# A change to a kernel

A Trainium2 kernel in raw Bass. Each change is traced through the code before it is run; then its result is given, and at the end why.

## The inputs

From the reference program:

~~~python
kernel_name = 'mk_seq_preln_d1_jaxref_r8_d914cf'
_drawn_inputs = setup_inputs
def setup_inputs(seed: int=0):
    np.random.seed(seed)
    _w = jnp.asarray
    def _L0_attn_setup():
        import jax, jax.numpy as jnp
        import numpy as np
        N_HEADS = 16
        HEAD_DIM = 64
        DIM = 128
        BATCH = 2
        SEQ = 256
        key = jax.random.key(seed)
        ks = jax.random.split(key, 6)
        hd = N_HEADS * HEAD_DIM
        scale_in = 1.0 / np.sqrt(DIM)
        scale_out = 1.0 / np.sqrt(hd)
        return {'x': jax.random.normal(ks[0], (BATCH, SEQ, DIM), dtype=jnp.float32), 'Wq': jax.random.normal(ks[1], (DIM, hd), dtype=jnp.float32) * scale_in, 'Wk': jax.random.normal(ks[2], (DIM, hd), dtype=jnp.float32) * scale_in, 'Wv': jax.random.normal(ks[3], (DIM, hd), dtype=jnp.float32) * scale_in, 'Wo': jax.random.normal(ks[4], (hd, DIM), dtype=jnp.float32) * scale_out, 'bo': jnp.zeros((DIM,), dtype=jnp.float32)}
    _L0_attn_in = _L0_attn_setup()
    def _L0_ffn_setup():
        import jax, jax.numpy as jnp
        import numpy as np
        NUM_EXPERTS = 160
        TOP_K = 8
        ROUTED_SCALE = 2.5
        HIDDEN = 128
        INTER = 64
        key = jax.random.key(seed)
        ks = jax.random.split(key, 7)
        B, S = (1, 256)
        return {'hidden_states': jax.random.normal(ks[0], (B, S, HIDDEN), dtype=jnp.float32), 'router_w': jax.random.normal(ks[1], (NUM_EXPERTS, HIDDEN), dtype=jnp.float32) * 0.02, 'expert_bias': jnp.zeros((NUM_EXPERTS,), dtype=jnp.float32), 'w_gate': jax.random.normal(ks[2], (NUM_EXPERTS, INTER, HIDDEN), dtype=jnp.float32) * 0.02, 'w_down': jax.random.normal(ks[3], (NUM_EXPERTS, HIDDEN, INTER), dtype=jnp.float32) * 0.02, 'w_gate_shared': jax.random.normal(ks[4], (INTER, HIDDEN), dtype=jnp.float32) * 0.02, 'w_down_shared': jax.random.normal(ks[5], (HIDDEN, INTER), dtype=jnp.float32) * 0.02}
    _L0_ffn_in = _L0_ffn_setup()
    _d = {'L0_attn_x': _L0_attn_in['x'], 'L0_attn_Wq': _L0_attn_in['Wq'], 'L0_attn_Wk': _L0_attn_in['Wk'], 'L0_attn_Wv': _L0_attn_in['Wv'], 'L0_attn_Wo': _L0_attn_in['Wo'], 'L0_attn_bo': _L0_attn_in['bo'], 'L0_ffn_router_w': _L0_ffn_in['router_w'], 'L0_ffn_expert_bias': _L0_ffn_in['expert_bias'], 'L0_ffn_w_gate': _L0_ffn_in['w_gate'], 'L0_ffn_w_down': _L0_ffn_in['w_down'], 'L0_ffn_w_gate_shared': _L0_ffn_in['w_gate_shared'], 'L0_ffn_w_down_shared': _L0_ffn_in['w_down_shared']}
    _x0 = _d['L0_attn_x']
    _d['L0_attn_x'] = jax.random.normal(jax.random.fold_in(jax.random.key(seed), 1), (16, 256, 128), dtype=_x0.dtype)
    del _x0
    return _d
def setup_inputs(seed=0):
    import zlib
    import numpy as np
    out = dict(_drawn_inputs(seed))
    spreads = {'L0_attn_bo': (0.0, 0.1), 'L0_ffn_expert_bias': (0.0, 0.578)}
    factors = {'L0_ffn_router_w': 3.685,
     'L0_ffn_w_gate': 3.522,
     'L0_ffn_w_down': 3.508,
     'L0_ffn_w_gate_shared': 3.117,
     'L0_ffn_w_down_shared': 3.07}
    for name, (base, spread) in spreads.items():
        noise = np.random.default_rng([zlib.crc32(name.encode()), seed]).standard_normal(out[name].shape)
        drawn = base * np.exp(spread * noise) if base else spread * noise
        out[name] = jnp.asarray(drawn.astype(out[name].dtype))
    for name, factor in factors.items():
        out[name] = (out[name] * factor).astype(out[name].dtype)
    return out
~~~

## The kernel

This version passes the check below. Parts that the changes do not touch are left out, as marked.

~~~python
import concourse.bass as bass
from concourse import mybir
from contextlib import ExitStack
F32 = mybir.dt.float32
F32R = mybir.dt.float32r
BF16 = mybir.dt.bfloat16
I32 = mybir.dt.int32
U32 = mybir.dt.uint32
ALU = mybir.AluOpType
ACT = mybir.ActivationFunctionType
AX = mybir.AxisListType
P = 128
B, SEQ, D = 16, 256, 128
H, DH = 16, 64
G = H // 2
T = B * SEQ
NT = T // P
TB = SEQ // P
E, INTER, TOPK = 160, 64, 8
ROUTED_SCALE = 2.5
EPS = 1e-5
NSTEP = B * G
NBLK = T * TOPK // P + E
GB = 4
RING = 4
YR = 4
E_EARLY = 90
SEQ_BLK = SEQ * TOPK // P
COMBINE_FROM = 14
WARM = 16
NGRP = NBLK // GB
BC = -(-NBLK // P)
TURNS = NGRP // RING
assert NGRP % RING == 0 and (TURNS - COMBINE_FROM) % YR == 0 and NT % YR == 0
assert RING * COMBINE_FROM >= (E + SEQ_BLK) // GB + RING
SCAT = [3, 4, 3, 3, 3]
SCAT_G = 6
assert sum(SCAT) == TB * TOPK
def build(nc, x, wqT, wkT, wv, wo, bo, rwT, ebias, wgd, wgsT, wdsT, out):
    slot_x = nc.dram_tensor("slot_x", [NBLK * P, D], F32).ap()
    block_y = nc.dram_tensor("block_y", [NBLK * P, D], F32).ap()
    with ExitStack() as ctx:
        def sb(name, shape, dt=F32, at=ctx):
            return at.enter_context(nc.sbuf_tensor(name, shape, dt))
        def sem(name):
            return ctx.enter_context(nc.semaphore(name))
        def wait(eng, s, value):
            if not isinstance(value, int) or value > 0:
                eng.wait_ge(s, value)
        held = {}
        def wait_apart(eng, s, value):
            if isinstance(value, int):
                wait(eng, s, value)
            else:
                eng.reg_mov(held[eng], value)
                eng.wait_ge(consts, 5)
                eng.wait_ge(s, held[eng])
        x_res = sb("x_res", [P, NT + TB, D])
        wE_res = sb("wE_res", [P, NT, TOPK])
        pos_u = sb("pos_u", [P, NT, TOPK], U32)
        ident = sb("ident", [P, P])
        ones_bf = sb("ones_bf", [P, P], BF16)
        tri = sb("tri", [P, P], BF16)
        mask_sum = sb("mask_sum", [P, E], BF16)
        blk_e = sb("blk_e", [P, BC])
        wgs_sb = sb("wgs_sb", [D, INTER])
        wds_sb = sb("wds_sb", [INTER, D])
        actx = ExitStack()
        with actx:
            def sa(name, shape, dt=F32):
                return sb(name, shape, dt, actx)
            xn2T_res = sa("xn2T_res", [P, T])
            rw_sb = sa("rw_sb", [D, E])
            eb_sb = sa("eb_sb", [P, TB, E])
# ... lines 75 to 111 left out
            part_sum = sa("part_sum", [P, E], BF16)
            top_s = sa("top_s", [P, TB, TOPK])
            top_w = sa("top_w", [P, TB, TOPK])
            top_i = sa("top_i", [P, TB, TOPK], U32)
            slot_m = sa("slot_m", [P, TB, E])
            slot8 = sa("slot8", [P, TB, TOPK])
            slot_u = sa("slot_u", [P, TB, TOPK], U32)
            e_of = sa("e_of", [P, TB, TOPK], U32)
            eq = sa("eq", [P, TB, TOPK, TOPK])
            eqw = sa("eqw", [P, TB, TOPK, TOPK])
            w_e = sa("w_e", [P, TB, TOPK])
            wsum = sa("wsum", [P, TB])
            wsc = sa("wsc", [P, TB])
            winv = sa("winv", [P, TB])
            m_hi = sa("m_hi", [D, H, D], F32R)
            m_lo = sa("m_lo", [D, H, D], F32R)
            wv_hi = sa("wv_hi", [D, H * DH], F32R)
            wv_lo = sa("wv_lo", [D, H * DH], F32R)
            wo_sb = sa("wo_sb", [P, G, D])
            bo_sb = sa("bo_sb", [P, TB, D])
            xn1 = sa("xn1", [P, TB, D])
            xnT_hi = sa("xnT_hi", [D, SEQ], F32R)
            xnT_lo = sa("xnT_lo", [D, SEQ], F32R)
            key_hi = sa("key_hi", [D, SEQ], F32R)
            key_lo = sa("key_lo", [D, SEQ], F32R)
            y_hi = sa("y_hi", [D, 2, 2, SEQ], F32R)
            y_lo = sa("y_lo", [D, 2, 2, SEQ], F32R)
            v_sb = sa("v_sb", [P, 2, TB, 2, P])
            p_sb = sa("p_sb", [P, 2, 2, TB, SEQ])
            pT_sb = sa("pT_sb", [P, 2, 2, TB, SEQ])
            oT_sb = sa("oT_sb", [P, 2, SEQ])
            negmax = sa("negmax", [P, 2, 2, TB])
            rowsum = sa("rowsum", [P, 2, 2, TB])
            rinv = sa("rinv", [P, 2, 2, TB])
            st1 = sa("st1", [P, TB, 6])
            mv1 = sa("mv1", [P, TB, 2])
            ve1 = sa("ve1", [P, TB])
            rs1 = sa("rs1", [P, TB])
            zero = sa("zero", [P, 1024])
            wqT_sb = sa("wqT_sb", [P, G, D])
            wkT_sb = sa("wkT_sb", [P, G, D])
            wv_sb = sa("wv_sb", [D, H * DH])
        yg = sb("yg", [P, YR, TOPK, D])
        blk_i = sb("blk_i", [P, NBLK], I32)
        xb = sb("xb", [P, RING, GB, D])
        xbT = sb("xbT", [D, 2, GB, P])
        y_b = sb("y_b", [P, 2, GB, D])
        acc = sb("acc", [P, YR, D])
        tok_idx = sb("tok_idx", [P, YR, TOPK], U32)
        h_b = sb("h_b", [P, 2, GB // 2, P])
        w_b = sb("w_b", [P, RING, GB, INTER + D])
        hs = sb("hs", [INTER, 2, 4 * P])
        w_all = sb("w_all", [P, E, INTER + D])
        def bank(name, n=1, c=ctx):
            return c.enter_context(nc.psum_tensor(name, [P, n, 512], F32))
        psS = bank("psS", 2)
        psT = bank("psT", 2)
        psY = bank("psY")
        psVM = bank("psVM")
        psO = bank("psO")
        psA = bank("psA")
        consts = sem("consts")
        s = {}
        for name in """x0_in x_in w0_in w1_in w2_in c_in we_in zfill yfill m_ps w_hi_ok w_lo_ok
                ln1_st ln1_ag ln1_ve ln1_rs ln1_xn xt_ps xt_hi xt_lo key_ok
                y_ps_q yh_ok yl_ok v_ps v_ok s_ps nm_ok p_ok ri_ok pn_ok pna_ok t_ps pt0_ok pt1_ok o_ps ot_ok ao_ps
                xb_ok x1_ok ln2_st ln2_ag ln2_ve ln2_rs ln2_xn x2t_ps x2t_ok x2r_ok lg_ps z_ok ez_ok den_ok
                pr_ok top_ok rep_ok mask_ok rk_ps rk_cp sum_ok sm_ok s8_ok su_ok xs_ok eo_ok ti_ok eq_ok eqw_ok
                ws_ok wc_ok wi_ok wn_ok we_ok wr_ok scat
                b_ps b_dve b_pool tab_ok nbi_ok nbs_ok new_ok scan_ok fn_ok of_ok sh_ok by_ok bs_ok sf_ok off_ok s1_ok mv_ok st_ok le_ok fr_ok fx_ok
                be_ok pu_ok
                w_cp xt2_ps xt2_ok g_ps h_ok y_ps y_ok
                idx_cp sh_ps hs_ok sho_ps shared_ok yw_ok ys_ok acc_ok""".split():
            s[name] = sem(name)
        ld = [sem(f"load{i}") for i in range(RING)]
        sty = [sem(f"store_y{i}") for i in range(2)]
        gat = [sem(f"gather{i}") for i in range(YR)]
        sto = [sem(f"store_out{i}") for i in range(YR)]
        def experts_of(eng, n):
            _, chosen = nc.values_load_multi_w_load_instructions(
                blk_i[0:1, bass.ds(n * GB, GB)], [eng.engine], min_val=0, max_val=E - 1,
                skip_runtime_bounds_check_because="the table holds min(expert, E - 1) of experts from 0")
            return chosen
        def live(b, g, lag, last=NSTEP):
            return not isinstance(b, int) or 0 <= G * b + g - lag < last
        def seq(b, lag):
            return not isinstance(b, int) or 0 <= b - lag < B
        def sequences(eng, body):
            body(0)
            body(1)
            body(2)
            with eng.Fori(3, B) as b:
                body(b)
            body(B)
            body(B + 1)
            body(B + 2)
        def heads(m, k):
            return m[:, k // 2 * 8 + k % 2:k // 2 * 8 + 8:2, :]
        def probs_transposed(eng, copy, h, g, u):
            wait(eng, s["t_ps"], 2 * u + h + 1)
            wait(eng, s["o_ps"], u - 1)
            copy(pT_sb[:, (g - 2) % 2, h].rearrange("p a t -> p (a t)"), psT[:, h, :]).then_inc(s[f"pt{h}_ok"], 1)
        block = ctx.enter_context(nc.Block())
        @block.sync
        def _(sp):
            xv = x.rearrange("b s d -> (b s) d").rearrange("(n p) d -> p n d", p=P)
            sp.dma_start(x_res[:, 0:TB, :], xv[:, 0:TB, :]).then_inc(s["x0_in"], 16)
            sp.dma_start(wqT_sb[:], wqT.rearrange("(g p) d -> p g d", p=P)).then_inc(s["w0_in"], 16)
            sp.dma_start(wkT_sb[:], wkT.rearrange("(g p) d -> p g d", p=P)).then_inc(s["w1_in"], 16)
            sp.dma_start(wv_sb[:], wv).then_inc(s["w2_in"], 16)
            sp.dma_start(x_res[:, TB:NT, :], xv[:, TB:NT, :]).then_inc(s["x_in"], 16)
            sp.dma_start(wo_sb[:], wo.rearrange("(g p) n -> p g n", p=P)).then_inc(s["c_in"], 16)
            sp.dma_start(rw_sb[:], rwT).then_inc(s["c_in"], 16)
            for i in range(TB):
                sp.dma_start(bo_sb[:, i, :], bo.partition_broadcast(P)).then_inc(s["c_in"], 16)
                sp.dma_start(eb_sb[:, i, :], ebias.partition_broadcast(P)).then_inc(s["c_in"], 16)
            sp.dma_start(wgs_sb[:], wgsT).then_inc(s["c_in"], 16)
            sp.dma_start(wds_sb[:], wdsT).then_inc(s["c_in"], 16)
            sp.wait_ge(consts, 5)
            for rows, filled in ((slot_x, "zfill"), (block_y, "yfill")):
                zv = rows.rearrange("(p k) d -> p (k d)", p=P).rearrange("p (c n) -> p c n", n=1024)
                nz = zv.shape[1]
                if filled == "yfill":
                    sp.wait_ge(s["zfill"], 16 * 4)
                for i in range(4):
                    sp.dma_start(zv[:, i * (nz // 4):(i + 1) * (nz // 4), :],
                                 zero[:, :].unsqueeze(1).broadcast_to([P, nz // 4, 1024])).then_inc(s[filled], 16)
            sp.wait_ge(s["w_lo_ok"], 5)
            sp.wait_ge(s["m_ps"], 1)
            sp.wait_ge(s["zfill"], 16 * 4)
            sp.wait_ge(s["yfill"], 16 * 4)
            sp.dma_start(w_all[:, E_EARLY:E], wgd[:, E_EARLY:E]).then_inc(s["we_in"], 16)
            sp.wait_ge(s["ao_ps"], NSTEP)
            sp.wait_ge(s["x1_ok"], B)
            sp.wait_ge(s["xb_ok"], B)
            sp.dma_start(w_all[:, 0:E_EARLY], wgd[:, 0:E_EARLY]).then_inc(s["we_in"], 16)
            sp.wait_ge(s["wr_ok"], B)
            sp.wait_ge(s["be_ok"], B)
            sp.wait_ge(s["x2r_ok"], B)
            sp.wait_ge(s["scat"], 16 * NT * TOPK)
            xv = slot_x.rearrange("(n b p) d -> n p b d", b=GB, p=P)
            def load_group(it, r, first):
                n = RING * it + r
                if not first:
                    sp.wait_ge(s["xt2_ps"], n - RING + 1)
                sp.dma_start(xb[:, r], xv[bass.ds(n, 1)].rearrange("o p b d -> (o p) b d")).then_inc(ld[r], 16)
            ov = out.rearrange("b s d -> (b s) d").rearrange("(n p) d -> n p d", p=P)
            def store_out(n, r):
                sp.wait_ge(s["acc_ok"], n + 1)
                sp.dma_start(ov[bass.ds(n, 1)].rearrange("o p d -> (o p) d"), acc[:, r, :]).then_inc(sto[r], 16)
            for r in range(RING):
                load_group(0, r, True)
            with sp.Fori(1, COMBINE_FROM) as it:
                for r in range(RING):
                    load_group(it, r, False)
            def turns(q, first):
                for k in range(YR):
                    for r in range(RING):
                        load_group(YR * q + (COMBINE_FROM + k), r, False)
                    if not first or k > 0:
                        store_out(YR * q + (k - 1), (k - 1) % YR)
            turns(0, True)
            with sp.Fori(1, (TURNS - COMBINE_FROM) // YR) as q:
                turns(q, False)
            store_out(TURNS - COMBINE_FROM - 1, YR - 1)
            with sp.Fori((TURNS - COMBINE_FROM) // YR, NT // YR) as q:
                for k in range(YR):
                    store_out(YR * q + k, k)
            for r in range(YR):
                sp.wait_ge(sto[r], 16 * (NT // YR))
        @block.tensor
        def _(pe):
            def split_product(dst, wsl, xsl, last):
                for n, (a, c) in enumerate(((0, 0), (0, 1), (1, 0))):
                    m = pe.matmul(dst, wsl[a], xsl[c], start=(n == 0), stop=(n == 2))
                if last is not None:
                    m.then_inc(last, 1)
            def body(b):
                for g in range(G):
# ... lines 291 to 302 left out
                    if live(b, g, 0):
# ... lines 304 to 307 left out
                        for h in range(2):
                            split_product(psY[:, 0, h * SEQ:(h + 1) * SEQ], (m_hi[:, 2 * g + h, :], m_lo[:, 2 * g + h, :]),
                                          (xnT_hi[:], xnT_lo[:]), s["y_ps_q"] if h == 1 else None)
                    if g == G - 1 and live(b, g, 0):
                        values_read(b, g)
                        if seq(b, 1):
                            wait(pe, s["z_ok"], b)
                        input_transpose(b + 1)
                    if live(b, g, 3):
# ... lines 317 to 325 left out
                        m.then_inc(s["o_ps"], 1)
                    if g % 2 == 0 and live(b, g, 0):
                        values(b, g)
                    if live(b, g, 2):
# ... lines 330 to 340 left out
                    if live(b, g, 4):
# ... lines 342 to 346 left out
                        for i in range(TB):
                            m = pe.matmul(psA[:, 0, i * P:(i + 1) * P], oT_sb[:, (g - 4) % 2, i * P:(i + 1) * P],
                                          wo_sb[:, gp, :], start=(gp == 0 and i == 0), stop=(gp == G - 1),
                                          skip_group_check=True)
                        m.then_inc(s["ao_ps"], 1)
                    if g == 1 and seq(b, 2):
                        values_read(b, g)
                        wait(pe, s["mask_ok"], b - 1)
                        wait(pe, s["sum_ok"], b - 1)
                        ranks(b)
                    if g == 5 and seq(b, 1):
                        values_read(b, g)
                        wait(pe, s["ln2_xn"], TB * b)
                        for i in range(TB):
                            m = pe.transpose(psVM[:, 0, i * P:(i + 1) * P], xn2[:, i, :], ident[:])
                        m.then_inc(s["x2t_ps"], 1)
                    if g == 6 and seq(b, 1):
                        values_read(b, g)
                        wait(pe, s["x2t_ok"], b)
                        for i in range(TB):
                            m = pe.matmul(psVM[:, 0, i * E:(i + 1) * E], xn2T[:, i * P:(i + 1) * P], rw_sb[:],
                                          start=True, stop=True)
                        m.then_inc(s["lg_ps"], 1)
            def values(b, g):
                wait(pe, s["v_ok"], G // 2 * b + g // 2)
                if g == 2 and seq(b, 2):
                    wait(pe, s["rk_cp"], b - 1)
                if g == 6 and seq(b, 1):
                    wait(pe, s["x2t_ok"], b)
                for i in range(TB):
                    r = slice(i * P, (i + 1) * P)
                    c = slice(g * P, (g + 2) * P)
                    split_product(psVM[:, 0, i * 2 * P:(i + 1) * 2 * P], (xnT_hi[:, r], xnT_lo[:, r]),
                                  (wv_hi[:, c], wv_lo[:, c]), s["v_ps"] if i == TB - 1 else None)
            def values_read(b, g):
                if live(b, 0, 0):
                    wait(pe, s["v_ok"], G // 2 * b + g // 2 + 1)
            def ranks(b):
                for i in range(TB):
                    o = psVM[:, 0, i * E:(i + 1) * E]
                    pe.matmul(o, tri[:], mask[:, i, :], start=True, stop=False)
                    for j in range(i):
                        pe.matmul(o, ones_bf[:], mask[:, j, :], start=False, stop=False)
                    pe.matmul(o, ones_bf[:], mask_sum[:], start=False, stop=True)
                o = psVM[:, 0, TB * E:(TB + 1) * E]
                pe.matmul(o, ones_bf[:], mask_sum[:], start=True, stop=False)
                for j in range(TB):
                    m = pe.matmul(o, ones_bf[:], mask[:, j, :], start=False, stop=(j == TB - 1))
                m.then_inc(s["rk_ps"], 1)
            def input_transpose(b):
                wait(pe, s["ln1_xn"], TB * (b + 1))
                for i in range(TB):
                    m = pe.transpose(psVM[:, 0, i * P:(i + 1) * P], xn1[:, i, :], ident[:])
                m.then_inc(s["xt_ps"], 1)
            pe.wait_ge(consts, 5)
            input_transpose(0)
            pe.wait_ge(s["w0_in"], 16)
            pe.wait_ge(s["w1_in"], 16)
            for g in range(G):
                for h in range(2):
                    r = slice(h * DH, (h + 1) * DH)
                    m = pe.matmul((psS, psT)[g // 4][:, h, g % 4 * D:(g % 4 + 1) * D], wqT_sb[r, g, :], wkT_sb[r, g, :],
                                  start=True, stop=True)
            m.then_inc(s["m_ps"], 1)
            pe.wait_ge(s["w_hi_ok"], 5)
            pe.wait_ge(s["w_lo_ok"], 5)
            pe.wait_ge(s["c_in"], 16 * (4 + 2 * TB))
            sequences(pe, body)
            pe.wait_ge(s["x2r_ok"], B)
# ... lines 416 to 419 left out
            def shared(n, r, first):
                if not first:
                    pe.wait_ge(s["hs_ok"], n - 1)
                pe.matmul((psO, psA)[r][0:INTER, 0, :], wgs_sb[:], xn2T_res[:, bass.ds(n * 4 * P, 4 * P)],
                          start=True, stop=True).then_inc(s["sh_ps"], 1)
                pe.wait_ge(s["hs_ok"], n + 1)
                if not first:
                    pe.wait_ge(s["shared_ok"], n - 1)
                for i in range(4):
                    m = pe.matmul(psT[:, r, i * P:(i + 1) * P], hs[:, r, i * P:(i + 1) * P], wds_sb[:], start=True, stop=True)
                m.then_inc(s["sho_ps"], 1)
# ... lines 431 to 441 left out
            m.then_inc(s["b_ps"], 1)
            pe.wait_ge(s["shared_ok"], NT // 4)
            for _ in range(WARM):
                pe.matmul(psS[:, 0, :], ident[:], xn2T_res[:, 0:4 * P], start=True, stop=True)
            pe.wait_ge(s["tab_ok"], 1)
            pe.wait_ge(s["shared_ok"], NT // 4)
            def transposes(it, r, n):
                par = r % 2
                pe.wait_ge(ld[r], 16 * (it + 1))
                wait(pe, s["xt2_ok"], n - 1)
                for i in range(GB):
                    m = pe.transpose(psT[:, par, i * P:(i + 1) * P], xb[:, r, i, :], ident[:])
                m.then_inc(s["xt2_ps"], 1)
            def gates(r, n):
                par = r % 2
                pe.wait_ge(s["xt2_ok"], n + 1)
                pe.wait_ge(s["w_cp"], n + 1)
                wait(pe, s["h_ok"], n - 1)
                for i in range(GB):
                    half = slice(i % 2 * INTER, (i % 2 + 1) * INTER)
                    m = pe.matmul(psS[half, par, i // 2 * P:(i // 2 + 1) * P], w_b[:, r, i, 0:INTER], xbT[:, par, i, :],
                                  start=True, stop=True)
                m.then_inc(s["g_ps"], 1)
            def downs(r, n):
                par = r % 2
                ps = ((psY, psVM), (psO, psA))[par]
                pe.wait_ge(s["h_ok"], n + 1)
                wait(pe, s["y_ok"], n - 1)
                for i in range(GB):
                    half = slice(i % 2 * INTER, (i % 2 + 1) * INTER)
                    m = pe.matmul(ps[i % 2][:, 0, i // 2 * P:(i // 2 + 1) * P], h_b[half, par, i // 2, :], w_b[half, r, i, INTER:],
                                  start=True, stop=True)
                m.then_inc(s["y_ps"], 1)
            def experts(it, first):
                for r in range(RING):
                    n = RING * it + r
                    transposes(it, r, n)
                    if not (first and r < 1):
                        gates((r - 1) % RING, n - 1)
                    if not (first and r < 2):
                        downs((r - 2) % RING, n - 2)
# ... lines 483 to 489 left out
        def _(act):
            act.wait_ge(s["w2_in"], 16)
            act.copy(wv_hi[:], wv_sb[:]).then_inc(s["w_hi_ok"], 1)
            act.wait_ge(s["m_ps"], 1)
            for k in range(4):
                act.activation(heads(m_hi, k), (psS, psT)[k // 2][:, k % 2, :].rearrange("p (g d) -> p g d", g=4),
                               ACT.Copy, scale=DH ** -0.5).then_inc(s["w_hi_ok"], 1)
            def body(b):
                for g in range(G):
                    step = G * b + g
                    if live(b, g, 0):
                        wait(act, s["y_ps_q"], step + 1)
                        wait(act, s["s_ps"], 2 * (step - 1))
                        act.copy(y_hi[:, g % 2].rearrange("p a t -> p (a t)"), psY[:, 0, :]).then_inc(s["yh_ok"], 1)
                    if g == 0 and live(b, g, 0):
                        wait(act, s["s_ps"], 2 * step)
                        wait(act, s["xt_hi"], b + 1)
# ... lines 507 to 509 left out
                    if live(b, g, 1):
# ... lines 511 to 513 left out
                        for h in range(2):
                            wait(act, s["nm_ok"], 2 * u + h + 1)
                            for qt in range(TB):
                                act.activation(p_sb[:, (g - 1) % 2, h, qt, :], psS[:, h, qt * SEQ:(qt + 1) * SEQ], ACT.Exp,
                                               bias=negmax[:, (g - 1) % 2, h, qt:qt + 1], scale=1.0,
                                               accum_out=rowsum[:, (g - 1) % 2, h, qt:qt + 1]).then_inc(s["p_ok"], 1)
                    if g % 2 == 0 and live(b, g, 0):
                        wait(act, s["v_ps"], G // 2 * b + g // 2 + 1)
                        wait(act, s["o_ps"], step - 2)
# ... lines 523 to 526 left out
                    if live(b, g, 1):
# ... lines 528 to 530 left out
                        act.activation(pq, pq, ACT.Copy, scale=rinv[:, (g - 1) % 2, 1, 1:2]).then_inc(s["pna_ok"], 1)
                    if g == 7 and seq(b, 1):
                        wait(act, s["z_ok"], b)
                        wait(act, s["den_ok"], b - 1)
                        act.activation(ez_sb[:], z_sb[:], ACT.Exp, scale=-1.0).then_inc(s["ez_ok"], 1)
                        wait(act, s["x2t_ok"], b)
                        act.copy(xn2T_res[:, bass.ds((b - 1) * SEQ, SEQ)], xn2T[:]).then_inc(s["x2r_ok"], 1)
            sequences(act, body)
            act.wait_ge(s["x2r_ok"], B)
            def shared(n, r, first):
                act.wait_ge(s["sh_ps"], n + 1)
                if not first:
                    act.wait_ge(s["sho_ps"], n - 1)
                act.activation(hs[:, r, :], (psO, psA)[r][0:INTER, 0, :], ACT.Silu).then_inc(s["hs_ok"], 1)
            for n in range(2):
                shared(n, n, True)
            with act.Fori(1, NT // 8) as it:
                for r in range(2):
                    shared(2 * it + r, r, False)
            act.wait_ge(s["sho_ps"], NT // 4)
            def evac(r, n):
                par = r % 2
                act.wait_ge(s["xt2_ps"], n + 1)
                wait(act, s["g_ps"], n - 1)
                act.copy(xbT[:, par].rearrange("p a t -> p (a t)"), psT[:, par, :]).then_inc(s["xt2_ok"], 1)
            def silu(r, n):
                par = r % 2
                act.wait_ge(s["g_ps"], n + 1)
                wait(act, s["y_ps"], n - 1)
                act.activation(h_b[:, par].rearrange("p k t -> p (k t)"), psS[:, par, 0:GB // 2 * P],
                               ACT.Silu).then_inc(s["h_ok"], 1)
            def outputs(r, n, first):
                par = r % 2
                act.wait_ge(s["y_ps"], n + 1)
                if not first:
                    act.wait_ge(sty[par], 8 * (n - par))
                for k in range(2):
                    m = act.copy(y_b[:, par, k::2, :], ((psY, psVM), (psO, psA))[par][k][:, 0, 0:GB // 2 * P].rearrange("p (a d) -> p a d", d=D))
                m.then_inc(s["y_ok"], 1)
            act.wait_ge(s["yfill"], 16 * 4)
            def store_y(r, n):
                par = r % 2
                act.wait_ge(s["y_ok"], n + 1)
                act.dma_start(block_y.rearrange("(n b p) d -> n p b d", b=GB, p=P)[bass.ds(n, 1)].rearrange("o p b d -> (o p) b d"),
                              y_b[:, par]).then_inc(sty[par], 16)
            def experts(it, first):
                for r in range(RING):
                    n = RING * it + r
                    evac(r, n)
                    if not (first and r < 3):
                        store_y((r - 3) % RING, n - 3)
                    if not (first and r < 1):
                        silu((r - 1) % RING, n - 1)
                    if not (first and r < 2):
                        outputs((r - 2) % RING, n - 2, first)
            experts(0, True)
            with act.Fori(1, NGRP // RING) as it:
                experts(it, False)
            silu(RING - 1, NGRP - 1)
            store_y(RING - 3, NGRP - 3)
            for k in (2, 1):
                outputs(RING - k, NGRP - k, False)
                store_y(RING - k, NGRP - k)
            for par in range(2):
                act.wait_ge(sty[par], 8 * NGRP)
        @block.gpsimd
        def _(pool):
# ... lines 598 to 602 left out
            pool.memset(half[:], -0.5).then_inc(consts, 1)
            pool.memset(zero[:], 0.0).then_inc(consts, 1)
            pool.memset(ones_bf[:], 1.0).then_inc(consts, 1)
            pool.memset(x_res[:, NT:NT + TB, :], 0.0).then_inc(consts, 1)
            pool.wait_ge(consts, 5)
            pool.wait_ge(s["ln1_ve"], 1)
# ... lines 609 to 613 left out
            pool.memset(ones_row[:], 1.0).then_inc(s["b_pool"], 1)
            pool.memset(mask_sum[:], 0.0).then_inc(s["sum_ok"], 1)
            pool.wait_ge(s["b_pool"], 8)
            pool.affine_select(out=tri[:], in_=tri[:], compare_op=ALU.is_ge, fill=1.0, base=0,
                               pattern=[[-1, P]], channel_multiplier=1).then_inc(s["b_pool"], 1)
            pool.iota(blk_num_i[:], pattern=[[P, BC]], base=0, channel_multiplier=1).then_inc(s["b_pool"], 1)
            def body(b):
                for g in range(G):
                    step = G * b + g
                    if g == 4 and seq(b, 1):
                        wait(pool, s["ln2_ve"], b)
                        pool.tensor_tensor(rs2[:], ve2[:], half[:], ALU.pow).then_inc(s["ln2_rs"], 1)
                    if g == 5 and (not isinstance(b, int) or b < B):
                        wait(pool, s["ln1_ve"], b + 2)
                        pool.tensor_tensor(rs1[:], ve1[:], half[:], ALU.pow).then_inc(s["ln1_rs"], 1)
                    if live(b, g, 1):
                        u = step - 1
                        wait_apart(pool, s["ri_ok"], u + 1)
                        for k in range(3):
                            pq = p_sb[:, (g - 1) % 2, k // 2, k % 2, :]
                            pool.tensor_scalar(pq, pq, rinv[:, (g - 1) % 2, k // 2, k % 2:k % 2 + 1], 1.0, ALU.mult,
                                               ALU.mult).then_inc(s["pn_ok"], 1)
                    if g == 2 and live(b, g, 0):
                        if isinstance(b, int) and b == 0:
                            pool.wait_ge(s["c_in"], 16 * (4 + 2 * TB))
                        wait(pool, s["ln1_xn"], TB * (b + 1))
                        xr = x_res[:, bass.ds(b * TB, TB), :]
                        pool.tensor_tensor(xr, xr, bo_sb[:], ALU.add).then_inc(s["xb_ok"], 1)
                    if g == 3 and seq(b, 2):
                        wait_apart(pool, s["mask_ok"], b - 1)
                        wait_apart(pool, s["scat"], 16 * TB * TOPK * (b - 2))
                        pool.tensor_scalar(xn2_src[:], xn2[:], 1.0, 1.0, ALU.mult, ALU.mult).then_inc(s["xs_ok"], 1)
                    scatter(b, g)
            def scatter(b, g):
                k = (g - SCAT_G) % G
                if k < len(SCAT) and seq(b, 2 if g >= SCAT_G else 3):
                    if k == 0:
                        wait_apart(pool, s["su_ok"], b - 1)
                        wait_apart(pool, s["xs_ok"], b - 1)
                        if isinstance(b, int) and b == 2:
                            pool.wait_ge(s["zfill"], 16 * 4)
                    k0 = sum(SCAT[:k])
                    for n in range(k0, k0 + SCAT[k]):
                        i, j = n // TOPK, n % TOPK
                        pool.indirect_dma_start(slot_x, bass.IndirectOffsetOnAxis(ap=slot_u[:, i, j:j + 1], axis=0),
                                                xn2_src[:, i, :], None).then_inc(s["scat"], 16)
            sequences(pool, body)
            pool.wait_ge(s["wr_ok"], B)
            pool.wait_ge(s["scat"], 16 * NT * TOPK)
            def gather(n, b, r):
                if not isinstance(n, int) or n >= YR:
                    pool.wait_ge(s["ys_ok"], n - YR + 1)
                if r % TB == 0:
                    for k in range(2):
                        pool.wait_ge(sty[k], 8 * SEQ_BLK // GB * b + 8 * (E + SEQ_BLK) // GB)
                pool.tensor_copy(tok_idx[:, r, :], pos_u[:, bass.ds(n, 1), :].rearrange("p o k -> p (o k)")).then_inc(s["idx_cp"], 1)
                wait_apart(pool, s["idx_cp"], n + 1)
                for k in range(TOPK):
                    pool.indirect_dma_start(yg[:, r, k, :], None, block_y,
                                            bass.IndirectOffsetOnAxis(ap=tok_idx[:, r, k:k + 1], axis=0)).then_inc(gat[r], 16)
            for n in range(YR):
                gather(n, n // TB, n)
            with pool.Fori(1, NT // YR) as q:
                for r in range(YR):
                    gather(YR * q + r, YR // TB * q + r // TB, r)
        @block.vector
        def _(dve):
            def ln_stats(b, which, st, mv, ve):
                if which == "ln2":
                    wait_apart(dve, s["x1_ok"], b + 1)
                for i in range(TB):
                    src = x_res[:, bass.ds(b * TB + i, 1), :].rearrange("p o d -> p (o d)")
                    m = dve.bn_stats(st[:, i, :], src)
                m.then_inc(s[which + "_st"], 1)
                wait_apart(dve, s[which + "_st"], b + 1)
                for i in range(TB):
                    m = dve.bn_aggr(mv[:, i, :], st[:, i, :])
                m.then_inc(s[which + "_ag"], 1)
                wait(dve, s[which + "_ag"], b + 1)
                dve.tensor_scalar(ve[:], mv[:, :, 1], EPS, None, ALU.add).then_inc(s[which + "_ve"], 1)
            def ln_apply(b, which, dst, mv, rs):
                wait(dve, s[which + "_rs"], b + 1)
                for i in range(TB):
                    src = x_res[:, bass.ds(b * TB + i, 1), :].rearrange("p o d -> p (o d)")
                    dve.tensor_scalar(dst[:, i, :], src, mv[:, i, 0:1], rs[:, i:i + 1], ALU.subtract,
                                      ALU.mult).then_inc(s[which + "_xn"], 1)
            def input_split(b):
                wait(dve, s["xt_ps"], b + 1)
                wait(dve, s["v_ps"], G // 2 * b)
                wait(dve, s["y_ps_q"], G * b)
                wait(dve, s["key_ok"], 2 * b)
                dve.tensor_copy(xnT_hi[:], psVM[:, 0, 0:SEQ]).then_inc(s["xt_hi"], 1)
                wait(dve, s["xt_hi"], b + 1)
                dve.tensor_tensor(xnT_lo[:], psVM[:, 0, 0:SEQ], xnT_hi[:].bitcast(F32), ALU.subtract).then_inc(s["xt_lo"], 1)
            held[dve] = dve.alloc_register("dve_wait")
            dve.wait_ge(s["x0_in"], 16)
            ln_stats(0, "ln1", st1, mv1, ve1)
            ln_apply(0, "ln1", xn1, mv1, rs1)
            input_split(0)
            dve.wait_ge(s["w_hi_ok"], 1)
            dve.tensor_tensor(wv_lo[:], wv_sb[:], wv_hi[:].bitcast(F32), ALU.subtract).then_inc(s["w_lo_ok"], 1)
            for k in range(4):
                dve.wait_ge(s["w_hi_ok"], k + 2)
                dve.scalar_tensor_tensor(out=heads(m_lo, k), in0=(psS, psT)[k // 2][:, k % 2, :].rearrange("p (g d) -> p g d", g=4),
                                         scalar=DH ** -0.5, in1=heads(m_hi, k).bitcast(F32), op0=ALU.mult,
                                         op1=ALU.subtract).then_inc(s["w_lo_ok"], 1)
            dve.wait_ge(s["x_in"], 16)
            dve.wait_ge(consts, 5)
            dve.wait_ge(s["b_pool"], 10)
            dve.tensor_copy(blk_num[:], blk_num_i[:]).then_inc(s["b_dve"], 1)
            dve.wait_ge(s["b_dve"], 1)
            dve.wait_ge(s["c_in"], 16 * (4 + 2 * TB))
            def choose(b, inverse_sums):
                n = b - 1
# ... lines 728 to 740 left out
            def slots(b, inverse_sums):
                n = b - 1
                last = TB * E
                wait(dve, s["rk_ps"], n)
                wait(dve, s["s1_ok"], n - 1)
                dve.tensor_copy(rank_sb[:].rearrange("p i e -> p (i e)"), psVM[:, 0, 0:last + E]).then_inc(s["rk_cp"], 1)
                inverse_sums()
                wait(dve, s["rk_cp"], n)
# ... lines 749 to 758 left out
            def row(t):
                return t[:].unsqueeze(1).broadcast_to([P, TB, E])
            def offsets(b, inverse_sums):
                n = b - 1
# ... lines 763 to 775 left out
            def slot_numbers(b, inverse_sums):
                n = b - 1
                wait(dve, s["bs_ok"], n)
                dve.tensor_tensor(offset[:], shifted[:], row(off_old), ALU.add).then_inc(s["off_ok"], 1)
                wait(dve, s["off_ok"], n)
                dve.scalar_tensor_tensor(out=slot1[:], in0=rank_sb[:, 0:TB, :], scalar=1.0, in1=offset[:], op0=ALU.add,
                                         op1=ALU.add).then_inc(s["s1_ok"], 1)
                inverse_sums()
            def new_state(b, inverse_sums):
                n = b - 1
                wait(dve, s["s1_ok"], n)
                dve.tensor_tensor(slot_m[:], slot1[:], mask[:], ALU.mult).then_inc(s["sm_ok"], 1)
                wait(dve, s["mv_ok"], n)
                dve.tensor_tensor(off_old[:], off_old[:], moved[:], ALU.add).then_inc(s["st_ok"], 1)
                dve.tensor_copy(nb_old[:], nb_i[:]).then_inc(s["st_ok"], 1)
                dve.tensor_scalar(top_old[:], nb_i[:], float(P), None, ALU.mult).then_inc(s["st_ok"], 1)
                dve.tensor_copy(n_taken[:], taken[:, E - 1:E]).then_inc(s["st_ok"], 1)
                inverse_sums()
            def chosen_slots(b, inverse_sums):
# ... lines 795 to 799 left out
                wait(dve, s["s8_ok"], n)
                wait(dve, s["scat"], 16 * TB * TOPK * (b - 2))
                dve.tensor_scalar(slot_u[:], slot8[:], -1.0, None, ALU.add).then_inc(s["su_ok"], 1)
                inverse_sums()
# ... lines 804 to 806 left out
                wait(dve, s["su_ok"], n)
                dve.tensor_copy(pos_u[:, bass.ds((b - 2) * TB, TB), :], slot_u[:]).then_inc(s["pu_ok"], 1)
            def part_counts(n):
                wait(dve, s["sum_ok"], n)
                dve.tensor_tensor(part_sum[:], mask_sum[:], mask[:, 0, :], ALU.add).then_inc(s["ws_ok"], 1)
                wait(dve, s["ws_ok"], n)
                dve.tensor_tensor(mask_sum[:], part_sum[:], mask[:, 1, :], ALU.add).then_inc(s["sum_ok"], 1)
# ... lines 814 to 827 left out
            def weights(b, inverse_sums):
# ... lines 829 to 836 left out
                dve.tensor_tensor(eq[:], e_of[:].unsqueeze(3).broadcast_to(shape),
                                  top_i[:].unsqueeze(2).broadcast_to(shape), ALU.is_equal).then_inc(s["eq_ok"], 1)
                wait(dve, s["pr_ok"], n)
                dve.tensor_reduce(wsum[:], top_w[:], AX.X, ALU.add).then_inc(s["wc_ok"], 1)
                wait(dve, s["eq_ok"], n)
                dve.tensor_tensor(eqw[:], eq[:], top_w[:].unsqueeze(2).broadcast_to(shape), ALU.mult).then_inc(s["eqw_ok"], 1)
                inverse_sums()
                wait(dve, s["wc_ok"], n)
# ... lines 845 to 851 left out
                dve.tensor_tensor(wE_res[:, bass.ds((b - 2) * TB, TB), :], w_e[:],
                                  winv[:].unsqueeze(2).broadcast_to([P, TB, TOPK]), ALU.mult).then_inc(s["wr_ok"], 1)
            def inverse_sums(b, g, step):
                if live(b, g, 1):
                    u = step - 1
                    wait(dve, s["p_ok"], 4 * u + 4)
                    wait(dve, s["pn_ok"], 3 * u - 3)
                    wait(dve, s["pna_ok"], u - 1)
                    dve.reciprocal(rinv[:, (g - 1) % 2], rowsum[:, (g - 1) % 2]).then_inc(s["ri_ok"], 1)
            def body(b):
                for g in range(G):
                    step = G * b + g
                    if live(b, g, 1):
                        u = step - 1
                        wait(dve, s["p_ok"], 4 * u - 4)
                        for h in range(2):
                            wait(dve, s["s_ps"], 2 * u + h + 1)
                            dve.tensor_reduce(negmax[:, (g - 1) % 2, h, :], psS[:, h, :].rearrange("p (i k) -> p i k", i=TB),
                                              AX.X, ALU.max, negate=True).then_inc(s["nm_ok"], 1)
                    if live(b, g, 0):
                        wait(dve, s["yh_ok"], step + 1)
# ... lines 873 to 916 left out
            def shared(n, r):
                dve.wait_ge(s["sho_ps"], n + 1)
                xr = x_res[:, bass.ds(4 * n, 4), :]
                dve.tensor_tensor(xr, psT[:, r, :].rearrange("p (i d) -> p i d", i=4), xr, ALU.add).then_inc(s["shared_ok"], 1)
# ... lines 921 to 923 left out
            dve.wait_ge(s["b_ps"], 1)
            dve.wait_ge(s["scat"], 16 * NT * TOPK)
            dve.tensor_scalar(blk_i[:], psY[:, 0, 0:NBLK], float(E - 1), None, ALU.min).then_inc(s["tab_ok"], 1)
            dve.wait_ge(s["tab_ok"], 1)
            dve.wait_ge(s["we_in"], 16 * 2)
            def weights_of(r, n, first):
                if not first:
                    dve.wait_ge(s["y_ps"], n - RING + 1)
                for i, e in enumerate(experts_of(dve, n)):
                    m = dve.tensor_copy(w_b[:, r, i, :], w_all[:, bass.ds(e, 1), :].rearrange("p o i -> p (o i)"))
                m.then_inc(s["w_cp"], 1)
            def combine(n, q, r):
                dve.wait_ge(gat[r], 16 * TOPK * (q + 1))
                w = wE_res[:, bass.ds(n, 1), :].rearrange("p o k -> p (o k)").unsqueeze(2).broadcast_to([P, TOPK, D])
                dve.tensor_tensor(yg[:, r], yg[:, r], w, ALU.mult).then_inc(s["yw_ok"], 1)
                dve.wait_ge(s["yw_ok"], n + 1)
                if not isinstance(q, int) or q > 0:
                    dve.wait_ge(sto[r], 16 * q)
                dve.tensor_reduce(acc[:, r, :], yg[:, r].rearrange("p k d -> p d k"), AX.X, ALU.add).then_inc(s["ys_ok"], 1)
                dve.wait_ge(s["ys_ok"], n + 1)
                dve.tensor_tensor(acc[:, r, :], acc[:, r, :], x_res[:, bass.ds(n, 1), :].rearrange("p o d -> p (o d)"),
                                  ALU.add).then_inc(s["acc_ok"], 1)
            def turn(it):
                for r in range(RING):
                    weights_of(r, RING * it + r, False)
# ... lines 949 to 962 left out
_OUTS = [((B, SEQ, D), "float32")]
def kernel(**inputs):
# ... lines 965 to 969 left out
    given = {
        "x": pre["x"], "WqT": pre["Wq"].T, "WkT": pre["Wk"].T, "Wv": pre["Wv"], "Wo": pre["Wo"], "bo": pre["bo"],
        "rwT": pre["router_w"].T, "ebias": pre["expert_bias"],
        "wgd": _np.concatenate([pre["w_gate"].transpose(2, 0, 1),
                                _np.tile(pre["w_down"].transpose(2, 0, 1), (2, 1, 1))], axis=2),
# ... lines 975 to 978 left out
    for name, a in given.items():
        a = _np.ascontiguousarray(a)
        arrays[f"in_{name}_dram"] = a
        args.append(nc.dram_tensor(f"in_{name}_dram", a.shape, _mybir.dt.from_np(a.dtype), kind="ExternalInput").ap())
    for i, (shape, dtype) in enumerate(_OUTS):
        dt = _mybir.dt.from_np(_np.dtype(dtype))
        args.append(nc.dram_tensor(f"out_{i}_dram", shape, dt, kind="ExternalOutput").ap())
# ... lines 986 to 989 left out
~~~

## The check

Each version is built for the chip and then run in the instruction-level simulator with its race detector on. The run must end, and the outputs must be finite and agree with the reference within bounds. A version can fail by a data race, a semaphore race, a deadlock, NaN or inf, wrong values, a read of memory that it has not written, or a refusal by the build. The simulator fills memory that was never written with NaN and refuses most reads of bytes that still belong to an earlier tile.

## Change 1, to the kernel above

~~~diff
--- before.py
+++ after.py
@@ -32,6 +32,7 @@
 BC = -(-NBLK // P)
 TURNS = NGRP // RING
 assert NGRP % RING == 0 and (TURNS - COMBINE_FROM) % YR == 0 and NT % YR == 0
+assert E + SEQ_BLK <= NBLK // 2
 assert RING * COMBINE_FROM >= (E + SEQ_BLK) // GB + RING
 SCAT = [3, 4, 3, 3, 3]
 SCAT_G = 6
@@ -157,7 +158,7 @@
         xbT = sb("xbT", [D, 2, GB, P])
         y_b = sb("y_b", [P, 2, GB, D])
         acc = sb("acc", [P, YR, D])
-        tok_idx = sb("tok_idx", [P, YR, TOPK], U32)
+        tok_idx = sb("tok_idx", [P, 2, YR, TOPK], U32)
         h_b = sb("h_b", [P, 2, GB // 2, P])
         w_b = sb("w_b", [P, RING, GB, INTER + D])
         hs = sb("hs", [INTER, 2, 4 * P])
@@ -172,7 +173,7 @@
         psA = bank("psA")
         consts = sem("consts")
         s = {}
-        for name in """x0_in x_in w0_in w1_in w2_in c_in we_in zfill yfill m_ps w_hi_ok w_lo_ok
+        for name in """x0_in x_in w0_in w1_in w2_in c_in we_in zfill_a zfill_b yfill m_ps w_hi_ok w_lo_ok
                 ln1_st ln1_ag ln1_ve ln1_rs ln1_xn xt_ps xt_hi xt_lo key_ok
                 y_ps_q yh_ok yl_ok v_ps v_ok s_ps nm_ok p_ok ri_ok pn_ok pna_ok t_ps pt0_ok pt1_ok o_ps ot_ok ao_ps
                 xb_ok x1_ok ln2_st ln2_ag ln2_ve ln2_rs ln2_xn x2t_ps x2t_ok x2r_ok lg_ps z_ok ez_ok den_ok
@@ -228,17 +229,16 @@
             sp.dma_start(wgs_sb[:], wgsT).then_inc(s["c_in"], 16)
             sp.dma_start(wds_sb[:], wdsT).then_inc(s["c_in"], 16)
             sp.wait_ge(consts, 5)
-            for rows, filled in ((slot_x, "zfill"), (block_y, "yfill")):
-                zv = rows.rearrange("(p k) d -> p (k d)", p=P).rearrange("p (c n) -> p c n", n=1024)
+            for rows, filled in ((slot_x, ("zfill_a", "zfill_b")), (block_y, ("yfill", "yfill"))):
+                zv = rows.rearrange("(c p k) d -> p c (k d)", p=P, k=8)
                 nz = zv.shape[1]
-                if filled == "yfill":
-                    sp.wait_ge(s["zfill"], 16 * 4)
+                if rows is block_y:
+                    sp.wait_ge(s["zfill_b"], 16 * 2)
                 for i in range(4):
                     sp.dma_start(zv[:, i * (nz // 4):(i + 1) * (nz // 4), :],
-                                 zero[:, :].unsqueeze(1).broadcast_to([P, nz // 4, 1024])).then_inc(s[filled], 16)
+                                 zero[:, :].unsqueeze(1).broadcast_to([P, nz // 4, 1024])).then_inc(s[filled[i // 2]], 16)
             sp.wait_ge(s["w_lo_ok"], 5)
             sp.wait_ge(s["m_ps"], 1)
-            sp.wait_ge(s["zfill"], 16 * 4)
             sp.wait_ge(s["yfill"], 16 * 4)
             sp.dma_start(w_all[:, E_EARLY:E], wgd[:, E_EARLY:E]).then_inc(s["we_in"], 16)
             sp.wait_ge(s["ao_ps"], NSTEP)
@@ -650,8 +650,9 @@
                     if k == 0:
                         wait_apart(pool, s["su_ok"], b - 1)
                         wait_apart(pool, s["xs_ok"], b - 1)
-                        if isinstance(b, int) and b == 2:
-                            pool.wait_ge(s["zfill"], 16 * 4)
+                        pool.wait_ge(s["zfill_a"], 16 * 2)
+                        if not isinstance(b, int) or b > 2:
+                            pool.wait_ge(s["zfill_b"], 16 * 2)
                     k0 = sum(SCAT[:k])
                     for n in range(k0, k0 + SCAT[k]):
                         i, j = n // TOPK, n % TOPK
@@ -660,22 +661,33 @@
             sequences(pool, body)
             pool.wait_ge(s["wr_ok"], B)
             pool.wait_ge(s["scat"], 16 * NT * TOPK)
-            def gather(n, b, r):
+            def slots_of(n, par):
+                pool.tensor_copy(tok_idx[:, par], pos_u[:, bass.ds(n, YR), :]).then_inc(s["idx_cp"], 1)
+            def gather(n, b, par, r):
                 if not isinstance(n, int) or n >= YR:
                     pool.wait_ge(s["ys_ok"], n - YR + 1)
                 if r % TB == 0:
                     for k in range(2):
                         pool.wait_ge(sty[k], 8 * SEQ_BLK // GB * b + 8 * (E + SEQ_BLK) // GB)
-                pool.tensor_copy(tok_idx[:, r, :], pos_u[:, bass.ds(n, 1), :].rearrange("p o k -> p (o k)")).then_inc(s["idx_cp"], 1)
-                wait_apart(pool, s["idx_cp"], n + 1)
                 for k in range(TOPK):
                     pool.indirect_dma_start(yg[:, r, k, :], None, block_y,
-                                            bass.IndirectOffsetOnAxis(ap=tok_idx[:, r, k:k + 1], axis=0)).then_inc(gat[r], 16)
-            for n in range(YR):
-                gather(n, n // TB, n)
-            with pool.Fori(1, NT // YR) as q:
+                                            bass.IndirectOffsetOnAxis(ap=tok_idx[:, par, r, k:k + 1], axis=0)).then_inc(gat[r], 16)
+            def gathers(q, par, last):
                 for r in range(YR):
-                    gather(YR * q + r, YR // TB * q + r // TB, r)
+                    gather(YR * q + r, YR // TB * q + r // TB, par, r)
+                    if r == YR - 1 and not last:
+                        slots_of(YR * q + YR, 1 - par)
+                if not last:
+                    wait_apart(pool, s["idx_cp"], q + 2)
+            slots_of(0, 0)
+            pool.wait_ge(s["idx_cp"], 1)
+            gathers(0, 0, False)
+            gathers(1, 1, False)
+            with pool.Fori(1, NT // YR // 2 - 1) as i:
+                for par in range(2):
+                    gathers(2 * i + par, par, False)
+            gathers(NT // YR - 2, 0, False)
+            gathers(NT // YR - 1, 1, True)
         @block.vector
         def _(dve):
             def ln_stats(b, which, st, mv, ve):
~~~

### Trace

1. The hunks, in order.
 - An added assert uses `E + SEQ_BLK` and `NBLK // 2`.
 - `tok_idx` grows from [P, 4, 8] to [P, 2, 4, 8], from 128 to 256 bytes per partition.
 - Semaphore `zfill` becomes `zfill_a` and `zfill_b`.
 - The fill of `slot_x` and `block_y` gets a new row layout. SP now waits for `zfill_b` at 32 before the `block_y` fill, and its later `zfill` wait is removed.
 - Pool's scatter waits for `zfill_a`, and from the second sequence on also for `zfill_b`.
 - Pool's gather copies four tiles of slot numbers at once into alternating halves of `tok_idx`. The `idx_cp` counts and the loop split change.

2. Constants. T = 4096, NT = 32, NBLK = 256 + 160 = 416, SEQ_BLK = 16. The assert is 176 <= 208 and holds. NGRP = 104 and TURNS = 26, so the older asserts are untouched.

3. The fill shape. There are 416 * 128 = 53248 rows. The view "(c p k) d -> p c (k d)" with p = 128 and k = 8 gives c = 52 and an inner run of 1024. Each of the four DMAs takes 13 chunks, against a source of [128, 13, 1024]. `filled[i // 2]` sends DMAs 0 and 1 to `zfill_a` (rows 0 to 26623, blocks 0 to 207) and DMAs 2 and 3 to `zfill_b` (blocks 208 to 415). For `block_y` both names are `yfill`, which totals 64. `rows is block_y` compares the same object. The shapes agree and every row is covered once.

4. Can the first sequence's scatter hit the unfilled half? In the b = 2 pass, g = 6 has k = 0 and waits for `zfill_a` >= 32. The rest of sequence 0 goes out at g = 7 and, in b = 3, at g = 0, 1, 2. The next k = 0 is b = 3, g = 6, which waits for `zfill_b` >= 32 before sequence 1. Sequence 0 uses at most 160 + 16 = 176 blocks, below 208, if blocks are numbered in order of taking. The gather's `8 * SEQ_BLK // GB * b + 8 * (E + SEQ_BLK) // GB` rests on the same bound. The bodies of `slots` and `offsets` are partly left out, so the numbering itself is taken from that bound.

5. Does a scatter count as touching all of `slot_x`? The passing gather reads `block_y` by index while the Activation queue still stores later groups there, ordered only up to the `sty` count. That passed with the detector on, so indexed accesses are judged by their rows. The split fill is sound for the scatter.

6. Are the counts on the new semaphores exact? Each of `zfill_a` and `zfill_b` gets 2 * 16 = 32, and every wait asks for 32. No partial count is waited on, so no other increments can meet these waits.

7. `tok_idx` reuse. `slots_of(0, 0)` writes half 0 and `idx_cp` becomes 1. `gathers(0, 0)` issues tiles 0 to 3, then `slots_of(4, 1)`, and waits for 2. In `gathers(1, 1)`, r = 3 waits for `ys_ok` >= 7 - 4 + 1 = 4, then `slots_of(8, 0)` overwrites half 0. `ys_ok` = 4 means tiles 0 to 3 were multiplied after `gat[r]` reached 128, so every DMA that read half 0 has ended. The loop `Fori(1, 3)` gives i = 1, 2 and q = 2 to 5; q = 6 and 7 follow. At q = 6, r = 3 the wait is 24 and `slots_of(28, 1)` overwrites the half used by q = 5, tiles 20 to 23. That is covered. Waits of q + 2 end at 8, which equals the eight copies. Operands are U32 SBUF on both sides, [P, 4, 8] each. Half alternation closes.

8. Moved first copy. The old first `tensor_copy` came after both `sty` waits. Now `slots_of(0, 0)` follows only `wr_ok` >= 16 and the full `scat` count. `tok_idx` is allocated after `actx` is closed, so it lies over attention-phase bytes. Its offset past the common base is 16384 + 1664 + 8192 + 4096 + 4096 + 2048 = 36480. `xn2T_res`, `rw_sb` and `eb_sb` fill the first 18304, and the tensors above 36480 begin among the left-out declarations. Whether the owner has a later reader cannot be told from the printed lines; this remains a possible second fault.

9. Removed SP wait. Before, `sp.wait_ge(s["zfill"], 16 * 4)` stood ahead of `sp.dma_start(w_all[:, E_EARLY:E], ...)`, and another ahead of the `block_y` fill. Now SP waits only for `zfill_b` and `yfill`. All fill DMAs read `zero`, which belongs to `actx`. Do the late columns of `w_all` lie over `zero`?
 - The tensors ahead of `w_all` add 36480 + 256 + 2048 + 12288 + 4096 = 55168 bytes, so expert 90 starts at 55168 + 90 * 768 = 124288 and `w_all` ends at 178048.
 - The printed `actx` tensors ahead of `zero` come to about 87 KB, and 37 lines are left out, so its exact address cannot be formed.
 - The late load is issued while attention runs, so it must start above live tensors such as `p_sb`, `oT_sb` and `rs1`. The tensors dead by then are exactly the last four: `zero`, `wqT_sb`, `wkT_sb`, `wv_sb`. The waits before it, `w_lo_ok`, `m_ps` and the fills, name their readers. An overlap with `zero` is strongly indicated.

10. Does anything else order the two `zfill_a` DMAs before that load? Pool waits for `zfill_a`, but at b = 2, and SP hears from Pool only through `xb_ok` >= 16, after the late load is issued. `w_lo_ok` and `m_ps` come from DVE and PE, which never wait for `zfill_a`. That leaves `zfill_b` and `yfill`, both issued later on the same SP queue. The Trainium skill, in "DMA: Bandwidth & Descriptors", says completion is not FIFO per issuing engine and names the completion semaphore as the ordering an author has. It also says a strongly ordered increment lands after earlier writes of the same SDMA engine. With all DMAs on 16 engines, the chip may well be safe, yet no semaphore edge carries it. A detector that follows semaphores finds a read of `zero` and a write of `w_all` on the same bytes, unordered.

11. Later users of `slot_x`. SP loads groups only after all scatters, and Pool had passed both fill waits. That chain is complete. One extra semaphore and 128 bytes are small growth.

12. Weighing. The scatter split, the gather alternation and the counts hold. The standing fault is the lost completion wait for `zfill_a` ahead of the late weight load, with step 8 behind it. Both would show as a data race. The doubts are the unseen address of `zero` and whether same-queue DMAs are taken as ordered. The forecast is a data race on the bytes of `zero`.

Verdict before the run: it fails with a data race (chance of passing: 40 in 100).

### Result

The version passed the check.

## Why change 1 passed

A near version failed with a data race:

~~~text
RaceCondition: Single-core race (core 0)
WRITE(tok_idx) without proper synchronization with prior op READ(tok_idx) that updates gather2 to 16, but this WRITE only waited on gather2 >= 0.
Prior Instruction I-4055 :  PL DMACopy out=[dt.float32@yg_set+2048:[[4096, 128], [1, 128]]] in=[dt.float32@block_y_set:[[128, 53248], [1, 128]], dt.uint32@tok_idx_set+16:[[64, 128], [1, 1]], R[Pool_last_index_4053]] queue=qPoolDynamic mode=Copy oob_is_err=True cce_op=AluOpType.bypass single_packet=False ant_dge_precooked=False  update:S[gather2]+=16
[cut]
~~~

From that version to this one:

~~~diff
--- before.py
+++ after.py
@@ -676,5 +676,5 @@
                 for r in range(YR):
                     gather(YR * q + r, YR // TB * q + r // TB, par, r)
-                    if r == 1 and not last:
+                    if r == YR - 1 and not last:
                         slots_of(YR * q + YR, 1 - par)
                 if not last:
~~~

The place most likely to break is the reuse of a half of `tok_idx`. Indirect DMAs read their offsets from it, while `slots_of` rewrites a whole half, four tiles at once. The line that keeps it right is `if r == YR - 1 and not last:`. At q = 1, r = 3 the gather has waited for `ys_ok` >= 7 - 4 + 1 = 4. The vector engine reaches that count only after waiting on `gat[r]` at 128 for each of tiles 0 to 3, so every reader of half 0 has ended before `slots_of(8, 0)` writes it.

The near version had `if r == 1`. There the last wait is for tile 5, `ys_ok` >= 2, which covers tiles 0 and 1 only. The message's prior read is `tok_idx_set+16` into `yg_set+2048`: 16 = 2 * 8 and 2048 = 2 * 8 * 128, so it is tile r = 2, k = 0, in half 0. The write "only waited on gather2 >= 0". The writer is cut from the message, but only `slots_of` writes `tok_idx`, and its first rewrite of half 0 after that read is `slots_of(8, 0)`.

The deciding rule comes from the message and the code: a rewrite by a compute instruction needs a wait or an explicit drain that implies the completion of each DMA still reading those bytes. Later trips hold too: at q = 6, r = 3 the wait is 24, which covers tiles 20 to 23.

The trace in hindsight. Step 7 found the deciding wait correctly. Steps 9, 10 and 12 went wrong by turning the dropped `zfill_a` wait into the standing fault. Step 9 assumed that `zero` lies under the late columns of `w_all`; the printed sizes place it at 87112 bytes plus the unprinted tensors, against 124288, so an overlap was inferred, not shown.

Step 10 also cited the rule that answers its own worry for the chip. All four fill DMAs have 128 partitions outermost, so each uses all 16 SDMA engines. `sp.wait_ge(s["zfill_b"], 16 * 2)` is the full count, and each strongly ordered increment lands after that engine's earlier writes, the `zfill_a` ones included. Those writes imply that `zero` had been read. Requiring a separate semaphore edge was an assumption about the checker. The run reported no race here, but does not show whether the bytes overlap or how the detector orders that queue. Step 10 was also wrong that SP hears from Pool only through `xb_ok`: `sp.wait_ge(consts, 5)` waits on Pool's memsets before the fills, though this is too early to carry `zfill_a`.

Step 8's possible second fault, the earlier first copy into `tok_idx`, was not reported in the passing version either.

To carry over. When offset copies for indirect DMAs are batched into alternating halves, find the last wait before each rewrite and check that it covers every tile whose DMAs read that half. When a wait on an earlier fill is dropped, check whether a full count on a later fill on the same queue, over the same SDMA engines, already implies it.
